# A change to a kernel

A Trainium2 kernel in raw Bass. Each change is traced through the code before it is run; then its result is given, and at the end why.

## The inputs

From the reference program:

~~~python
kernel_name = 'mk_conv_preact_d2_conv_nhwc512_r2_5e03ec'
_drawn_inputs = setup_inputs
def setup_inputs(seed: int=0):
    np.random.seed(seed)
    _w = jnp.asarray
    def _rec_inputs():
        import jax
        import jax.numpy as jnp
        _gk = jax.random.key(seed)
        x = -0.0003929 + 0.9999 * jax.random.normal(jax.random.fold_in(_gk, 1), (8, 32, 32, 256), jnp.float32)
        return x
    x = _rec_inputs()
    def _L0_conv_setup():
        import jax, jax.numpy as jnp
        import numpy as np
        DIM = 256
        NUM_HEADS = 8
        B, NW, W = (8, 32, 32)
        key = jax.random.key(seed)
        k1, k2, k3 = jax.random.split(key, 3)
        x = jax.random.normal(k1, (B, NW, W, DIM), dtype=jnp.float32)
        w_qkv = jax.random.normal(k2, (DIM, 3 * DIM), dtype=jnp.float32) * DIM ** (-0.5)
        w_proj = jax.random.normal(k3, (DIM, DIM), dtype=jnp.float32) * DIM ** (-0.5)
        b_proj = jnp.zeros((DIM,), dtype=jnp.float32)
        return {'x': x, 'w_qkv': w_qkv, 'w_proj': w_proj, 'b_proj': b_proj}
    _L0_conv_all = _L0_conv_setup()
    _L0_conv_in = {k: v for k, v in _L0_conv_all.items() if k in ('w_qkv', 'w_proj', 'b_proj')}
    del _L0_conv_all
    def _L1_conv_setup():
        import jax, jax.numpy as jnp
        import numpy as np
        key = jax.random.key(seed)
        k1, k2, k3, k4, k5 = jax.random.split(key, 5)
        B, H, W, C = (4, 32, 32, 256)
        ratio = 8
        d = C // ratio
        x = jax.random.normal(k1, (B, H, W, C), dtype=jnp.float32)
        Wq = jax.random.normal(k2, (C, d), dtype=jnp.float32) * np.sqrt(2.0 / C)
        Wk = jax.random.normal(k3, (C, d), dtype=jnp.float32) * np.sqrt(2.0 / C)
        Wv = jax.random.normal(k4, (C, C), dtype=jnp.float32) * np.sqrt(2.0 / C)
        gamma = jax.random.normal(k5, (1,), dtype=jnp.float32)
        return {'x': x, 'Wq': Wq, 'Wk': Wk, 'Wv': Wv, 'gamma': gamma}
    _L1_conv_all = _L1_conv_setup()
    _L1_conv_in = {k: v for k, v in _L1_conv_all.items() if k in ('Wq', 'Wk', 'Wv', 'gamma')}
    del _L1_conv_all
    return {'x': x, 'L0_conv_w_qkv': _L0_conv_in['w_qkv'], 'L0_conv_w_proj': _L0_conv_in['w_proj'], 'L0_conv_b_proj': _L0_conv_in['b_proj'], 'L1_conv_Wq': _L1_conv_in['Wq'], 'L1_conv_Wk': _L1_conv_in['Wk'], 'L1_conv_Wv': _L1_conv_in['Wv'], 'L1_conv_gamma': _L1_conv_in['gamma']}
def setup_inputs(seed=0):
    import zlib
    import numpy as np
    out = dict(_drawn_inputs(seed))
    spreads = {'L0_conv_b_proj': (0.0, 0.1)}
    factors = {}
    for name, (base, spread) in spreads.items():
        noise = np.random.default_rng([zlib.crc32(name.encode()), seed]).standard_normal(out[name].shape)
        drawn = base * np.exp(spread * noise) if base else spread * noise
        out[name] = jnp.asarray(drawn.astype(out[name].dtype))
    for name, factor in factors.items():
        out[name] = (out[name] * factor).astype(out[name].dtype)
    return out
~~~

## The kernel

This version passes the check below. Parts that the changes do not touch are left out, as marked.

~~~python
import concourse.bass as bass
from concourse import mybir
from contextlib import ExitStack
F32 = mybir.dt.float32
F16 = mybir.dt.float16
ALU = mybir.AluOpType
ACT = mybir.ActivationFunctionType
X = mybir.AxisListType.X
P = 128
IMAGES, TOKENS, CH = 8, 1024, 256
TILES = TOKENS // P
CT = CH // P
CHUNK = 512
CHUNKS = TOKENS // CHUNK
TPC = CHUNK // P
HEADS, DH = 8, 32
WIN = 32
GROUP = 8
DVE_HIGH = (1, 3, 4)
VCOL = CH + 2
EPS = 1e-5
ROW_SCALE = 2.0 ** 15
def nth(b, per, n):
    return b * per + n
def build(nc, x, w_qkv, w_proj, b_proj, wq1, wk1, wv1, gamma, ident_d, group_d, masks_d, out):
    x_v = x.rearrange("b (t y) w c -> b t (y w) c", t=TILES)
    out_v = out.rearrange("b (t y) w c -> b t (y w) c", t=TILES)
    with ExitStack() as ctx:
        def sb(name, shape, dt=F32):
            return ctx.enter_context(nc.sbuf_tensor(name, shape, dt))
        def sem(name):
            return ctx.enter_context(nc.semaphore(name))
        ident = sb("ident", [P, P])
        group_avg = sb("group_avg", [P, P])
        masks = sb("masks", [P, 2])
        bias = sb("bias", [P, CH])
# ... lines 37 to 52 left out
        xin = sb("xin", [P, TILES, CH])
        xb = sb("xb", [P, TILES, CH])
        x1 = sb("x1", [P, TILES, CH])
        a_xT = sb("a_xT", [P, CT, TOKENS])
        a_nh, a_nl = sb("a_nh", [P, CT, TOKENS], F16), sb("a_nl", [P, CT, TOKENS], F16)
# ... lines 58 to 69 left out
        b_nh, b_nl = sb("b_nh", [P, CT, TOKENS], F16), sb("b_nl", [P, CT, TOKENS], F16)
        b_xT = sb("b_xT", [P, CT, TOKENS])
# ... lines 72 to 83 left out
        norm = {k: dict(st=sb(k + "st", [P, CT, CHUNKS, 6]), mv=sb(k + "mv", [P, CT, 2]),
                        gm=sb(k + "gm", [P, CT]), d=sb(k + "d", [P, CT]), e=sb(k + "e", [P, CT]),
                        ve=sb(k + "ve", [P, CT]), r=sb(k + "r", [P, CT]), nb=sb(k + "nb", [P, CT])) for k in "ab"}
# ... lines 87 to 94 left out
        pa = ctx.enter_context(nc.psum_tensor("pa", [P, 4, CHUNK], F32))
        pb = ctx.enter_context(nc.psum_tensor("pb", [P, 4, CHUNK], F32))
# ... lines 97 to 115 left out
        a_v = sem("a_v")
# ... lines 117 to 136 left out
        b_v = sem("b_v")
# ... lines 138 to 149 left out
        b_pv = sem("b_pv")
        b_yinv = sem("b_yinv")
# ... lines 152 to 154 left out
        n_ = {k: {e: sem(f"{k}n_{e}") for e in (
            "tr",
            "xt",
            "bn",
            "mv",
            "gm",
            "gmc",
            "dev",
            "sq",
            "var",
            "gv",
            "ve",
            "r",
            "nb",
            "xn",
            "nh",
            "nl",
        )} for k in "ab"}
        bufs = {"a": dict(src=xin, xT=a_xT, nh=a_nh, nl=a_nl, ps=pa, col=384, **norm["a"], **{"s_" + k: v for k, v in n_["a"].items()}),
                "b": dict(src=x1, xT=b_xT, nh=b_nh, nl=b_nl, ps=pb, col=0, **norm["b"], **{"s_" + k: v for k, v in n_["b"].items()})}
        def after(eng, s, value):
            if not (isinstance(value, int) and value <= 0):
                eng.wait_ge(s, value)
        def all_steps(eng, first, second):
            def peeled(half, i):
                half(i, *(0 <= n < IMAGES for n in (i, i - 1, i + 1, i + 2)))
            for i in range(-1, 2):
                peeled(first, i)
                peeled(second, i)
# ... lines 184 to 189 left out
        def split3(out_ap, lhs, rhs, start=True, stop=True):
            (lh, ll), (rh, rl) = lhs, rhs
            nc.tensor.matmul(out_ap, lh, rh, start=start, stop=False)
            nc.tensor.matmul(out_ap, lh, rl, start=False, stop=False)
            return nc.tensor.matmul(out_ap, ll, rh, start=False, stop=stop)
        def last_image(b):
            return isinstance(b, int) and b == IMAGES - 1
        def result_bank(b, it):
            if last_image(b):
                it = it % 6
                return pa[:, it, :] if it < 4 else pb[:, it - 2, :]
            return pb[:, 2 + it % 2, :]
        def out_banks(g):
            return pa[:, 2 * g:2 * g + 2, :].rearrange("p a (n i us) -> p (a n) us i", i=4, us=8)
        def out_parts(part, g):
            return o_src.rearrange("p u s l g (n i) -> p l g n (u s) i", i=4)[:, part, g]
        def store_pair(eng, b, j):
            dst = out_v[b] if isinstance(b, int) else out_v[bass.ds(b, 1)].rearrange("o t p c -> (o t) p c")
            eng.wait_ge(b_y, nth(b, 8, 2 * j + 2))
            eng.nop(nofuse=True)
            eng.dma_start(dst[2 * j:2 * j + 2].rearrange("t p c -> p t c"), y[:, 2 * j:2 * j + 2, :]).then_inc(b_out[j], 16)
        block = ctx.enter_context(nc.Block())
        @block.sync
        def _(sp):
            sp.dma_start(ident[:], ident_d).then_inc(s_const, 16)
            def load(b):
                for c in range(CHUNKS):
                    after(sp, n_["a"]["tr"], nth(b, 4, 0))
                    sp.nop(nofuse=True)
                    after(sp, a_xb, nth(b, 1, 0))
                    sp.nop(nofuse=True)
                    src = x_v[b] if isinstance(b, int) else x_v[bass.ds(b, 1)].rearrange("o t p c -> (o t) p c")
                    sp.dma_start(xin[:, c * TPC:(c + 1) * TPC, :],
                                 src[c * TPC:(c + 1) * TPC].rearrange("t p c -> p t c")).then_inc(a_load[c], 16)
            def b_stacks(b):
                sp.wait_ge(b_qkl, nth(b, 2, 2))
                sp.nop(nofuse=True)
                after(sp, b_st, nth(b, 8, 0))
                sp.nop(nofuse=True)
                sp.dma_start(q_stack[0:64, :], qk_hl[0:64, :]).then_inc(b_stack, 16)
                sp.dma_start(k_stack[32:96, :], qk_hl[64:128, :]).then_inc(b_stack, 16)
                sp.dma_start(q_stack[64:96, :], qk_hl[0:32, :]).then_inc(b_stack, 16)
                sp.dma_start(k_stack[0:32, :], qk_hl[64:96, :]).then_inc(b_stack, 16)
            def a_regroup(b):
                sp.wait_ge(a_ol, nth(b, 2, 2))
                sp.nop(nofuse=True)
                after(sp, a_y, nth(b, 4, 0))
                sp.nop(nofuse=True)
                for r in range(4):
                    for s in range(4):
                        sp.dma_start(o_dst[32 * s:32 * s + 32, r], o_src[32 * r:32 * r + 32, :, s]).then_inc(a_ox, 16)
            def k_spread(b, c):
                sp.wait_ge(a_ke, nth(b, 4, 2 * c + 2))
                sp.nop(nofuse=True)
                after(sp, a_o, nth(b, 1, 0))
                sp.nop(nofuse=True)
                cols = slice(c * CHUNK, (c + 1) * CHUNK)
                for r in range(4):
                    rows = slice(32 * r, 32 * r + 32)
                    sp.dma_start(diag[rows, :, r, cols], qkT[rows, 2:4, cols]).then_inc(a_kd[c], 16)
            def p_spread(b, c):
                sp.wait_ge(a_pt, nth(b, 2, c + 1))
                sp.nop(nofuse=True)
                sp.wait_ge(a_s, nth(b, 2, 2))
                sp.nop(nofuse=True)
                for w in range(4):
                    rows = slice(32 * w, 32 * w + 32)
                    sp.dma_start(diag[rows, c, w, :], pT[rows, c, :]).then_inc(a_pd[c], 16)
            def first(i, b, o, m, f):
                if m: p_spread(i + 1, 0)
                if o: store_pair(sp, i - 1, 0)
                if m: p_spread(i + 1, 1)
                for j in (1, 2):
                    if o: store_pair(sp, i - 1, j)
            def second(i, b, o, m, f):
                more = f and not (isinstance(i, int) and i + 3 >= IMAGES)
                if m: a_regroup(i + 1)
                if more and not m: load(i + 3)
                if f: k_spread(i + 2, 0)
                if f: k_spread(i + 2, 1)
                if m: b_stacks(i + 1)
                if more and m: load(i + 3)
# ... lines 272 to 281 left out
        def _(pe):
            def transposes(k, b, jobs):
                u = bufs[k]
                for j in jobs:
                    c, ct = divmod(j, CT)
                    if k == "a":
                        bank = j
                        pe.wait_ge(a_load[c], nth(b, 16, 16))
                        after(pe, a_sub, nth(b, 2, 0))
                    else:
                        bank = 2 + j % 2
                        pe.wait_ge(a_x1, nth(b, 4, 2 * (c + 1)))
                        if j < 2:
                            after(pe, b_vl, nth(b, 4, j - 1))
                        else:
                            pe.wait_ge(u["s_xt"], nth(b, 4, j - 1))
                    for t in range(TPC):
                        last = nc.tensor.transpose(u["ps"][:, bank, t * P:(t + 1) * P],
                                                   u["src"][:, c * TPC + t, ct * P:(ct + 1) * P], ident[:])
                    last.then_inc(u["s_tr"], 1)
            def group_mean(k, b):
                u = bufs[k]
                pe.wait_ge(u["s_mv"], nth(b, 2, 2))
                nc.tensor.matmul(pb[:, 2, u["col"]:u["col"] + CT], group_avg[:], u["mv"][:, :, 0], start=True, stop=True).then_inc(u["s_gm"], 1)
            def group_var(k, b):
                u = bufs[k]
                pe.wait_ge(u["s_var"], nth(b, 1, 1))
                nc.tensor.matmul(pb[:, 3, u["col"]:u["col"] + CT], group_avg[:], u["e"][:], start=True, stop=True).then_inc(u["s_gv"], 1)
            def project_T(out_ap, wh, wl, cols, c, nh, nl):
                tok = slice(c * CHUNK, (c + 1) * CHUNK)
                for ct in range(CT):
                    last = split3(out_ap, (wh[:, ct, cols], wl[:, ct, cols]), (nh[:, ct, tok], nl[:, ct, tok]),
                                  start=(ct == 0), stop=(ct == CT - 1))
                return last
            def project(out_ap, lhs, wh, wl, cols):
                for ct in range(CT):
                    last = split3(out_ap, (lhs[0][:, ct], lhs[1][:, ct]), (wh[:, ct, cols], wl[:, ct, cols]),
                                  start=(ct == 0), stop=(ct == CT - 1))
                return last
            def a_project_qk(b, c, ds):
                for d in ds:
                    pe.wait_ge(n_["a"]["nl"], nth(b, 4, 2 * c + 2))
                    if c == 0:
                        after(pe, a_ol, nth(b, 2, 0))
                    elif d < 2:
                        pe.wait_ge(a_qe, nth(b, 4, d + 1))
                    elif isinstance(b, int) and b == 0:
                        pe.wait_ge(a_ke, nth(b, 4, d - 1))
                    else:
                        pe.wait_ge(a_x1, nth(b, 4, d - 3))
                    project_T(pa[:, d, :], wqkv_h, wqkv_l, slice(d * P, (d + 1) * P), c, a_nh, a_nl).then_inc(a_qk, 1)
            def a_project_v(b, js):
                for j in js:
# ... lines 335 to 338 left out
                    for t in range(2):
                        tok = slice((2 * j + t) * P, (2 * j + t + 1) * P)
                        last = project(pb[:, j % 2, t * CH:(t + 1) * CH], (a_nh[:, :, tok], a_nl[:, :, tok]),
                                       wqkv_h, wqkv_l, slice(2 * CH, 3 * CH))
                    last.then_inc(a_v, 1)
            def a_scores(b):
                pe.wait_ge(a_qe, nth(b, 4, 4))
# ... lines 346 to 359 left out
            def a_output(b, b_next, c):
                if c == 0:
                    pe.wait_ge(a_sub, nth(b, 2, 2))
                    pe.nop(nofuse=True)
                    if b_next:
                        pe.wait_ge(n_["a"]["xt"], nth(b, 4, 8))
                        pe.nop(nofuse=True)
                pe.wait_ge(a_pd[c], nth(b, 64, 64))
# ... lines 368 to 390 left out
            def b_project_qk(b, b_next, c):
                pe.wait_ge(n_["b"]["nl"], nth(b, 4, 2 * c + 2))
                if b_next:
                    pe.wait_ge(a_ve, nth(b, 4, 7 + c))
                else:
                    after(pe, b_exp, nth(b, 8, 0))
                project_T(pb[:, c, :], wqk1_h, wqk1_l, slice(0, P), c, b_nh, b_nl).then_inc(b_qk, 1)
            def b_project_v(b, f, js):
                for j in js:
                    if f and j == 0:
                        pe.wait_ge(n_["a"]["ve"], nth(b, 1, 3))
                    if j < 2:
                        after(pe, b_y, nth(b, 8, j - 1))
                    else:
                        pe.wait_ge(b_vl, nth(b, 4, j - 1))
                    for t in range(2):
                        tok = slice((2 * j + t) * P, (2 * j + t + 1) * P)
                        last = project(pb[:, 2 + j % 2, t * CH:(t + 1) * CH], (b_nh[:, :, tok], b_nl[:, :, tok]), wv1_h, wv1_l, slice(0, CH))
                    last.then_inc(b_v, 1)
            def b_energy(b, it, b_next):
                pe.wait_ge(b_stack, nth(b, 64, 64))
                if it == 0:
                    pe.wait_ge(b_qkl, nth(b, 2, 2))
                else:
                    pe.wait_ge(b_max, nth(b, 8, it))
                for c in range(CHUNKS):
                    last = nc.tensor.matmul(pb[:, c, :], k_stack[0:96, it * P:(it + 1) * P],
                                            q_stack[0:96, c * CHUNK:(c + 1) * CHUNK], start=True, stop=True)
                last.then_inc(b_s, 1)
            def b_max_rows(b):
                pe.wait_ge(b_mxl, nth(b, 1, 1))
                for it in range(TILES):
                    last = nc.tensor.matmul(pb[96:98, it // TPC, (it % TPC) * P:(it % TPC + 1) * P],
                                            max_hl[:, it, :], ident_h[:], start=True, stop=True)
                last.then_inc(b_row, 1)
            def b_energy_T(b, jt):
                if jt == 0:
                    pe.wait_ge(b_rows, nth(b, 1, 1))
                else:
                    pe.wait_ge(b_exp, nth(b, 8, jt))
                for c in range(CHUNKS):
                    last = nc.tensor.matmul(pb[:, c, :], q_stack[0:98, jt * P:(jt + 1) * P],
                                            k_stack[0:98, c * CHUNK:(c + 1) * CHUNK], start=True, stop=True)
                last.then_inc(b_st, 1)
            def b_output(b, it, b_next, jts=range(TILES)):
                if last_image(b):
                    pe.wait_ge(b_el, nth(b, 8, jts[-1] + 1))
                    if it >= 6:
                        pe.wait_ge(b_y, nth(b, 8, it - 5))
                elif jts[0] == 0:
                    pe.wait_ge(b_el, nth(b, 8, 8))
                    if it >= 2:
                        pe.wait_ge(b_y, nth(b, 8, it - 1))
                    else:
                        pe.wait_ge(b_vl, nth(b, 4, 4))
                rows = slice(it * P, (it + 1) * P)
                for jt in jts:
                    last = split3(result_bank(b, it)[:, 0:CH + 1], (e_h[:, jt, rows], e_l[:, jt, rows]),
                                  (v_h[:, jt, 0:CH + 1], v_l[:, jt, 0:CH + 1]), start=(jt == 0), stop=(jt == TILES - 1))
                if jts[-1] == TILES - 1:
                    last.then_inc(b_pv, 1)
            def first(i, b, o, m, f):
                for it in range(4):
                    if o and not last_image(i - 1): b_output(i - 1, it, b, range(0, 4))
                    if b and it == 1: b_energy(i, 0, m)
                    if f and it == 3: transposes("a", i + 2, range(4))
                    if o and not last_image(i - 1): b_output(i - 1, it, b, range(4, 8))
                    if b and it >= 1: b_energy(i, it, m)
                for it in range(4, 8):
                    if o and last_image(i - 1):
                        if it >= 6: b_output(i - 1, it, b)
                        continue
                    if o: b_output(i - 1, it, b, range(0, 4))
                    if m and it == 5: a_output(i + 1, f, 0)
                    if m and it == 6: a_output(i + 1, f, 1)
                    if b and it == 7: b_energy(i, it, m)
                    if o: b_output(i - 1, it, b, range(4, 8))
                    if b and it < 7: b_energy(i, it, m)
                    if f and it == 4: group_mean("a", i + 2)
                    if f and it == 5: group_var("a", i + 2)
            def outputs_behind(b, jts):
                for jt in jts:
                    if jt == 0:
                        pe.wait_ge(b_vl, nth(b, 4, 4))
                    for it in range(6):
                        b_output(b, it, False, (jt,))
            def second(i, b, o, m, f):
                if b: b_project_v(i, f, (0,))
                if b: b_max_rows(i)
                if b: b_project_v(i, f, (1,))
                if b: b_energy_T(i, 0)
                if b: b_project_v(i, f, (2,))
                if f: a_project_qk(i + 2, 0, (0,))
                if b: b_energy_T(i, 1)
                if f: a_project_qk(i + 2, 0, (1,))
                if b and not f: b_project_v(i, f, (3,))
                if b: b_energy_T(i, 2)
                if f: a_project_qk(i + 2, 0, (2, 3))
                if b: b_energy_T(i, 3)
                if f: a_project_qk(i + 2, 1, (0,))
                if last_image(i): outputs_behind(i, (0,))
                if b: b_energy_T(i, 4)
                if b and f: b_project_v(i, f, (3,))
                if last_image(i): outputs_behind(i, (1,))
                if f: a_project_qk(i + 2, 1, (1,))
                if b: b_energy_T(i, 5)
                if last_image(i): outputs_behind(i, (2,))
                if m: a_projection(i + 1, f, (0, 1))
                if b: b_energy_T(i, 6)
                if last_image(i): outputs_behind(i, (3,))
                if m: a_projection(i + 1, f, (2,))
                if m: transposes("b", i + 1, (0, 1))
                if m: a_projection(i + 1, f, (3,))
                if b: b_energy_T(i, 7)
                if last_image(i): outputs_behind(i, range(4, 8))
                if f: a_project_qk(i + 2, 1, (2,))
                if f: a_project_qk(i + 2, 1, (3,))
                if m: transposes("b", i + 1, (2, 3))
                for j in range(4):
                    if m and j == 2: group_var("b", i + 1)
                    if f: a_project_v(i + 2, (j,))
                    if m and j == 0: group_mean("b", i + 1)
                if f: a_scores(i + 2)
                for c in range(CHUNKS):
                    if m: b_project_qk(i + 1, f, c)
            pe.wait_ge(s_const, 80)
            pe.wait_ge(s_wmax, 1)
            nc.tensor.transpose(pb[0:5, 0, 0:P], wmax[:], ident[:]).then_inc(s_wmaxT, 1)
            pe.wait_ge(s_diag, 1)
            nc.tensor.matmul(pb[:, 1, 0:5], ones5[:], wmax_diag[:], start=True, stop=True).then_inc(s_unit_ps, 1)
            first(-2, False, False, False, True)
            pe.wait_ge(s_ready, 1)
# ... lines 523 to 528 left out
        def _(act):
            def copy_T(k, b, jobs):
                u = bufs[k]
                for j in jobs:
                    c, ct = divmod(j, CT)
                    act.wait_ge(u["s_tr"], nth(b, 4, j + 1))
                    if j == 0:
                        after(act, u["s_nl"], nth(b, 4, 0))
                    nc.scalar.activation(u["xT"][:, ct, c * CHUNK:(c + 1) * CHUNK], u["ps"][:, j if k == "a" else 2 + j % 2, :], ACT.Copy).then_inc(u["s_xt"], 1)
            def normalise(k, b, chunks=range(CHUNKS)):
                u = bufs[k]
                act.wait_ge(u["s_nb"], nth(b, 1, 1))
                for c in chunks:
                    for ct in range(CT):
                        v = u["xT"][:, ct, c * CHUNK:(c + 1) * CHUNK]
                        nc.scalar.activation(v, v, ACT.Identity,
                                             scale=u["r"][:, ct:ct + 1], bias=u["nb"][:, ct:ct + 1]).then_inc(u["s_xn"], 1)
            def a_copy_q(b, c):
                for d in range(2):
                    act.wait_ge(a_qk, nth(b, 8, 4 * c + d + 1))
                    after(act, a_s, nth(b, 2, 0))
                    nc.scalar.activation(qkT[:, d, c * CHUNK:(c + 1) * CHUNK], pa[:, d, :], ACT.Copy, scale=f_q[:, 0:1]).then_inc(a_qe, 1)
            def a_copy_v(b, js):
                for j in js:
                    act.wait_ge(a_v, nth(b, 4, j + 1))
                    after(act, a_o, nth(b, 1, 0))
                    nc.scalar.activation(v_tok[:, 2 * j:2 * j + 2, :].rearrange("p t n -> p (t n)"), pb[:, j % 2, :], ACT.Copy).then_inc(a_ve, 1)
            def a_exponential(b, c):
                act.wait_ge(a_sub, nth(b, 2, c + 1))
                nc.scalar.activation(s32[:, c, :], s32[:, c, :], ACT.Exp).then_inc(a_exp, 1)
            def a_out_high(b):
                act.wait_ge(a_o, nth(b, 1, 1))
                after(act, a_ox, nth(b, 256, 0))
                for g in range(2):
                    last = nc.scalar.activation(out_parts(0, g), out_banks(g), ACT.Copy)
                last.then_inc(a_oh, 1)
            def b_qk_high(b):
                for c in range(CHUNKS):
                    act.wait_ge(b_qk, nth(b, 2, c + 1))
                    nc.scalar.activation(qk_h[:, c * CHUNK:(c + 1) * CHUNK], pb[:, c, :], ACT.Copy).then_inc(b_qkh, 1)
            def b_v_high(b, js):
                for j in js:
                    act.wait_ge(b_v, nth(b, 4, j + 1))
                    after(act, b_pv, nth(b, 8, 0))
                    nc.scalar.activation(v_h[:, 2 * j:2 * j + 2, 0:CH], pb[:, 2 + j % 2, :].rearrange("p (t n) -> p t n", t=2), ACT.Copy).then_inc(b_vh, 1)
            def b_rows_in(b):
                act.wait_ge(b_row, nth(b, 1, 1))
                nc.scalar.activation(k_stack[96:98, :], pb[96:98, 0:2, :].rearrange("p a n -> p (a n)"), ACT.Copy).then_inc(b_rows, 1)
            def b_exponential(b, jt):
                act.wait_ge(b_st, nth(b, 8, jt + 1))
                after(act, b_el, nth(b, 8, jt - 1))
                src = pb[:, 0:2, :].rearrange("p a n -> p (a n)")
                if jt not in DVE_HIGH:
                    nc.scalar.activation(e_h[:, jt, :], src, ACT.Exp, scale=f_energy[:, 0:1])
                nc.scalar.activation(e32[:, jt % 2, :], src, ACT.Exp, scale=f_energy[:, 0:1]).then_inc(b_exp, 1)
            def first(i, b, o, m, f):
                if m: a_exponential(i + 1, 1)
                if f: copy_T("a", i + 2, range(4))
                if f: normalise("a", i + 2)
                if m: a_out_high(i + 1)
            def second(i, b, o, m, f):
                if b: b_v_high(i, (0,))
                if b: b_rows_in(i)
                if b: b_v_high(i, (1,))
                if b: b_exponential(i, 0)
                if o: store_pair(act, i - 1, 3)
                if b: b_exponential(i, 1)
                if b: b_v_high(i, (2,) if f else (2, 3))
                if b: b_exponential(i, 2)
                if f: a_copy_q(i + 2, 0)
                if b: b_exponential(i, 3)
                if b: b_exponential(i, 4)
                if b and f: b_v_high(i, (3,))
                if f: a_copy_q(i + 2, 1)
                for jt in range(5, 7):
                    if b: b_exponential(i, jt)
                if m: copy_T("b", i + 1, (0, 1))
                if b: b_exponential(i, 7)
                if m: copy_T("b", i + 1, (2, 3))
                if f: a_copy_v(i + 2, (0, 1, 2))
                if m: normalise("b", i + 1, (0,))
                if f: a_copy_v(i + 2, (3,))
                if m: normalise("b", i + 1, (1,))
                if m: b_qk_high(i + 1)
                if f: a_exponential(i + 2, 0)
            act.dma_start(wqkv_f, w_qkv.rearrange("(a p) n -> p a n", p=P)).then_inc(s_wqkv, 16)
            act.dma_start(wv1_f, wv1.rearrange("(a p) n -> p a n", p=P)).then_inc(s_wv1, 16)
            act.dma_start(group_avg[:], group_d).then_inc(s_const, 16)
            act.dma_start(masks[:], masks_d).then_inc(s_const, 16)
            act.dma_start(bias[:], b_proj.rearrange("(o n) -> o n", o=1).broadcast_to([P, CH])).then_inc(s_const, 16)
            act.dma_start(gam[:], gamma.rearrange("(o n) -> o n", o=1).broadcast_to([P, 1])).then_inc(s_const, 16)
            def weights_high(ns):
                for n in ns:
                    w, h, l, u = scaled[n]
                    nc.scalar.activation(h, w, ACT.Copy, scale=unit_inv[:, u:u + 1]).then_inc(s_high, 1)
            act.wait_ge(s_unit, 1)
            weights_high((0,))
            first(-2, False, False, False, True)
# ... lines 627 to 630 left out
        def _(dve):
            def stats(k, b, chunks=range(CHUNKS)):
                u = bufs[k]
                for c in chunks:
                    for ct in range(CT):
                        dve.wait_ge(u["s_xt"], nth(b, 4, c * CT + ct + 1))
                        nc.vector.bn_stats(u["st"][:, ct, c, :], u["xT"][:, ct, c * CHUNK:(c + 1) * CHUNK]).then_inc(u["s_bn"], 1)
                if chunks[-1] != CHUNKS - 1:
                    return
                dve.wait_ge(u["s_bn"], nth(b, 4, 4))
                dve.nop(nofuse=True)
                for ct in range(CT):
                    nc.vector.bn_aggr(u["mv"][:, ct, :], u["st"][:, ct].rearrange("p c s -> p (c s)")).then_inc(u["s_mv"], 1)
            def group_mean(k, b):
                u = bufs[k]
                dve.wait_ge(u["s_gm"], nth(b, 1, 1))
                nc.vector.tensor_scalar(u["gm"][:], pb[:, 2, u["col"]:u["col"] + CT], -1.0, None, ALU.mult).then_inc(u["s_gmc"], 1)
                dve.wait_ge(u["s_gmc"], nth(b, 1, 1))
                nc.vector.tensor_tensor(u["d"][:], u["mv"][:, :, 0], u["gm"][:], ALU.add).then_inc(u["s_dev"], 1)
                dve.wait_ge(u["s_dev"], nth(b, 1, 1))
                nc.vector.tensor_tensor(u["e"][:], u["d"][:], u["d"][:], ALU.mult).then_inc(u["s_sq"], 1)
                dve.wait_ge(u["s_sq"], nth(b, 1, 1))
                nc.vector.tensor_tensor(u["e"][:], u["e"][:], u["mv"][:, :, 1], ALU.add).then_inc(u["s_var"], 1)
            def group_scale(k, b):
                u = bufs[k]
                dve.wait_ge(u["s_gv"], nth(b, 1, 1))
                nc.vector.tensor_scalar(u["ve"][:], pb[:, 3, u["col"]:u["col"] + CT], EPS, None, ALU.add).then_inc(u["s_ve"], 1)
            def norm_high(k, b):
                u = bufs[k]
                for c in range(CHUNKS):
                    for ct in range(CT):
                        j = c * CT + ct
                        dve.wait_ge(u["s_xn"], nth(b, 4, j + 1))
                        after(dve, a_v if k == "a" else b_v, nth(b, 4, 0))
                        nc.vector.tensor_copy(u["nh"][:, ct, c * CHUNK:(c + 1) * CHUNK], u["xT"][:, ct, c * CHUNK:(c + 1) * CHUNK]).then_inc(u["s_nh"], 1)
            def a_copy_k(b, c):
                for d in range(2, 4):
                    dve.wait_ge(a_qk, nth(b, 8, 4 * c + d + 1))
                    after(dve, a_s, nth(b, 2, 0))
                    nc.vector.tensor_copy(qkT[:, d, c * CHUNK:(c + 1) * CHUNK], pa[:, d, :]).then_inc(a_ke, 1)
            def a_maximum(b, c):
                dve.wait_ge(a_s, nth(b, 2, c + 1))
                s = pa[:, 2 * c:2 * c + 2, :].rearrange("p a (n k) -> p (a n) k", k=WIN)
                nc.vector.tensor_reduce(a_rmax[:, c, :], s, X, ALU.max).then_inc(a_max, 1)
                dve.wait_ge(a_max, nth(b, 2, c + 1))
                if c == 0:
                    after(dve, a_ox, nth(b, 256, 0))
                nc.vector.tensor_tensor(s32[:, c, :].rearrange("p (n k) -> p n k", k=WIN), s,
                                        a_rmax[:, c, :].unsqueeze(2).broadcast_to([P, 32, WIN]), ALU.subtract).then_inc(a_sub, 1)
            def a_row_sum(b, c):
                dve.wait_ge(a_exp, nth(b, 2, c + 1))
                nc.vector.tensor_reduce(a_rsum[:, c, :], s32[:, c, :].rearrange("p (n k) -> p n k", k=WIN), X, ALU.add).then_inc(a_sum, 1)
                dve.wait_ge(a_sum, nth(b, 2, c + 1))
                nc.vector.reciprocal(a_rinv[:, c, :], a_rsum[:, c, :]).then_inc(a_inv, 1)
            def a_transpose(b, c):
                dve.wait_ge(a_prob, nth(b, 2, c + 1))
                after(dve, a_y, nth(b, 4, 0))
                nc.vector.transpose(pT[:, c, :], s32[:, c, :]).then_inc(a_pt, 1)
            def a_out_low(b, g):
                dve.wait_ge(a_oh, nth(b, 1, 1))
                nc.vector.tensor_tensor(out_parts(1, g), out_banks(g), out_parts(0, g), ALU.subtract).then_inc(a_ol, 1)
            def a_residual(b, js):
                dve.wait_ge(a_xb, nth(b, 1, 1))
                after(dve, n_["b"]["tr"], nth(b, 4, 0))
                for j in js:
                    after(dve, b_copy, nth(b, 4, j - 3))
                    dve.wait_ge(a_y, nth(b, 4, j + 1))
                    nc.vector.scalar_tensor_tensor(x1[:, 2 * j:2 * j + 2, :].rearrange("p t n -> p (t n)"), pa[:, 2 + j % 2, :], f_proj[:, 0:1],
                                                   xb[:, 2 * j:2 * j + 2, :].rearrange("p t n -> p (t n)"), ALU.mult, ALU.add).then_inc(a_x1, 1)
            def b_qk_low(b):
                after(dve, b_stack, nth(b, 64, 0))
                for c in range(CHUNKS):
                    dve.wait_ge(b_qkh, nth(b, 2, c + 1))
                    cols = slice(c * CHUNK, (c + 1) * CHUNK)
                    nc.vector.scalar_tensor_tensor(qk_hl[:, cols], qk_h[:, cols], masks[:, 0:1], pb[:, c, :],
                                                   ALU.mult, ALU.add).then_inc(b_qkl, 1)
            def b_v_low(b, js):
                for j in js:
                    dve.wait_ge(b_vh, nth(b, 4, j + 1))
                    nc.vector.tensor_tensor(v_l[:, 2 * j:2 * j + 2, 0:CH], pb[:, 2 + j % 2, :].rearrange("p (t n) -> p t n", t=2),
                                            v_h[:, 2 * j:2 * j + 2, 0:CH], ALU.subtract).then_inc(b_vl, 1)
            def b_maximum(b, it):
                dve.wait_ge(b_s, nth(b, 8, it + 1))
                nc.vector.tensor_reduce(max_neg[:, it:it + 1], pb[:, 0:2, :].rearrange("p a n -> p (a n)"),
                                        X, ALU.max, negate=True).then_inc(b_max, 1)
            def b_max_split(b):
                dve.wait_ge(b_max, nth(b, 8, 8))
                nc.vector.tensor_scalar(max_hl[:, :, 0], max_neg[:], 1.0 / ROW_SCALE, None, ALU.mult).then_inc(b_mxh, 1)
                dve.wait_ge(b_mxh, nth(b, 1, 1))
                nc.vector.scalar_tensor_tensor(max_hl[:, :, 1], max_neg[:], 1.0 / ROW_SCALE, max_hl[:, :, 0],
                                               ALU.mult, ALU.subtract).then_inc(b_mxl, 1)
            def b_exp_low(b, jt):
                dve.wait_ge(b_exp, nth(b, 8, jt + 1))
                if jt in DVE_HIGH:
                    nc.vector.tensor_copy(e_h[:, jt, :], e32[:, jt % 2, :]).then_inc(b_eh, 1)
                    dve.wait_ge(b_eh, nth(b, len(DVE_HIGH), DVE_HIGH.index(jt) + 1))
                nc.vector.tensor_tensor(e_l[:, jt, :], e32[:, jt % 2, :], e_h[:, jt, :], ALU.subtract).then_inc(b_el, 1)
            def b_result(b, it):
                dve.wait_ge(b_copy, nth(b, 4, it // 2 + 1))
                dve.wait_ge(b_pv, nth(b, 8, it + 1))
                nc.vector.reciprocal(y_inv[:, it:it + 1], result_bank(b, it)[:, CH:CH + 1]).then_inc(b_yinv, 1)
                dve.wait_ge(b_yinv, nth(b, 8, it + 1))
                nc.vector.tensor_tensor(y_fac[:, it:it + 1], y_inv[:, it:it + 1], f_out[:, 0:1], ALU.mult).then_inc(b_yfac, 1)
                dve.wait_ge(b_yfac, nth(b, 8, it + 1))
                nc.vector.scalar_tensor_tensor(y[:, it, :], result_bank(b, it)[:, 0:CH], y_fac[:, it:it + 1], y[:, it, :],
                                               ALU.mult, ALU.add).then_inc(b_y, 1)
            def first(i, b, o, m, f):
                if m: a_row_sum(i + 1, 0)
                if m: a_maximum(i + 1, 1)
                if o: b_result(i - 1, 0)
                if m: a_transpose(i + 1, 0)
                if b: b_maximum(i, 0)
                if m: a_row_sum(i + 1, 1)
                if o: b_result(i - 1, 1)
                if b: b_maximum(i, 1)
                if m: a_transpose(i + 1, 1)
                if b: b_maximum(i, 2)
                if o: b_result(i - 1, 2)
                if b: b_maximum(i, 3)
                if o: b_result(i - 1, 3)
                if f: stats("a", i + 2)
                if b: b_maximum(i, 4)
                if f: group_mean("a", i + 2)
                if o: b_result(i - 1, 4)
                if b: b_maximum(i, 5)
                if f: group_scale("a", i + 2)
                if o: b_result(i - 1, 5)
                if b: b_maximum(i, 6)
                if f: norm_high("a", i + 2)
                if o: b_result(i - 1, 6)
                if b: b_maximum(i, 7)
                if b: b_max_split(i)
                if o: b_result(i - 1, 7)
            def second(i, b, o, m, f):
                if m: a_out_low(i + 1, 0)
                if b: b_v_low(i, (0,))
                if m: a_out_low(i + 1, 1)
                if b: b_v_low(i, (1,))
                if b: b_exp_low(i, 0)
                if b: b_v_low(i, (2,))
                if b: b_exp_low(i, 1)
                if b and not f: b_v_low(i, (3,))
                if b: b_exp_low(i, 2)
                if f: a_copy_k(i + 2, 0)
                if b: b_exp_low(i, 3)
                if b: b_exp_low(i, 4)
                if b and f: b_v_low(i, (3,))
                if m: a_residual(i + 1, (0,))
                if b: b_exp_low(i, 5)
                if m: a_residual(i + 1, (1, 2))
                if b: b_exp_low(i, 6)
                if m: a_residual(i + 1, (3,))
                if m: stats("b", i + 1, (0,))
                if f: a_copy_k(i + 2, 1)
                if m: stats("b", i + 1, (1,))
                if m: group_mean("b", i + 1)
                if b: b_exp_low(i, 7)
                if m: group_scale("b", i + 1)
                if m: norm_high("b", i + 1)
                if f: a_maximum(i + 2, 0)
                if m: b_qk_low(i + 1)
            chain = [0]
            def link(ins):
                chain[0] += 1
                ins.then_inc(s_chain, 1)
                dve.wait_ge(s_chain, chain[0])
            for n, w, landed, count in ((0, wqkv_f, s_wqkv, 16), (1, wp_f, s_wp, 16), (2, wqk1_f[:, :, 0:32], s_wqk1, 64),
                                        (3, wqk1_f[:, :, 64:96], s_wqk1, 64), (4, wv1_f, s_wv1, 16)):
# ... lines 799 to 803 left out
            dve.wait_ge(s_wmaxT, 1)
            link(nc.vector.tensor_reduce(wmax_all[:], pb[0:5, 0, 0:P], X, ALU.max))
            link(nc.vector.tensor_scalar(wmax_all[:], wmax_all[:], 1e-30, 2.0, ALU.max, ALU.mult))
            link(nc.vector.memset(ones5[:], 1.0))
            nc.vector.tensor_scalar(wmax_diag[:], ident[0:5, 0:5], wmax_all[:, 0:1], None, ALU.mult).then_inc(s_diag, 1)
            dve.wait_ge(s_unit_ps, 1)
            link(nc.vector.tensor_copy(unit[:], pb[:, 1, 0:5]))
# ... lines 811 to 815 left out
            def weights_low(ns):
                for n in ns:
                    w, h, l, u = scaled[n]
                    dve.wait_ge(s_high, n + 1)
                    nc.vector.scalar_tensor_tensor(l, w, unit_inv[:, u:u + 1], h, ALU.mult, ALU.subtract).then_inc(s_ready, 1)
            weights_low((0,))
            first(-2, False, False, False, True)
            weights_low(range(1, 5))
            second(-2, False, False, False, True)
            all_steps(dve, first, second)
        @block.gpsimd
        def _(pool):
            def rstd(k, b):
                u = bufs[k]
                pool.wait_ge(u["s_ve"], nth(b, 1, 1))
                nc.gpsimd.tensor_tensor(u["r"][:], u["ve"][:], minus_half[:], ALU.pow).then_inc(u["s_r"], 1)
                pool.wait_ge(u["s_r"], nth(b, 1, 1))
                nc.gpsimd.tensor_tensor(u["nb"][:], u["gm"][:], u["r"][:], ALU.mult).then_inc(u["s_nb"], 1)
            def norm_low(k, b):
                u = bufs[k]
                for c in range(CHUNKS):
                    for ct in range(CT):
                        j = c * CT + ct
                        cols = slice(c * CHUNK, (c + 1) * CHUNK)
                        pool.wait_ge(u["s_nh"], nth(b, 4, j + 1))
                        nc.gpsimd.tensor_tensor(u["nl"][:, ct, cols], u["xT"][:, ct, cols], u["nh"][:, ct, cols], ALU.subtract).then_inc(u["s_nl"], 1)
            def add_bias(b):
                for c in range(CHUNKS):
                    pool.wait_ge(a_load[c], nth(b, 16, 16))
                after(pool, a_x1, nth(b, 4, 0))
                nc.gpsimd.tensor_tensor(xb[:], xin[:], bias[:].unsqueeze(1).broadcast_to([P, TILES, CH]), ALU.add).then_inc(a_xb, 1)
            def a_probabilities(b, c):
                pool.wait_ge(a_inv, nth(b, 2, c + 1))
                v = s32[:, c, :].rearrange("p (n k) -> p n k", k=WIN)
                nc.gpsimd.tensor_tensor(v, v, a_rinv[:, c, :].unsqueeze(2).broadcast_to([P, 32, WIN]), ALU.mult).then_inc(a_prob, 1)
            def b_keep(b, j):
                pool.wait_ge(a_x1, nth(b, 4, j + 1))
                after(pool, b_out[j], nth(b, 16, 0))
                pool.nop(nofuse=True)
                nc.gpsimd.tensor_copy(y[:, 2 * j:2 * j + 2, :], x1[:, 2 * j:2 * j + 2, :]).then_inc(b_copy, 1)
            def first(i, b, o, m, f):
                if m: a_probabilities(i + 1, 0)
                if m: a_probabilities(i + 1, 1)
                if b: b_keep(i, 0)
                if f: rstd("a", i + 2)
                if f: norm_low("a", i + 2)
                for j in (1, 2):
                    if b: b_keep(i, j)
            def second(i, b, o, m, f):
                if b: b_keep(i, 3)
                if f: add_bias(i + 2)
                if m: rstd("b", i + 1)
                if m: norm_low("b", i + 1)
            nc.gpsimd.memset(q_stack[96:128, :], ROW_SCALE).then_inc(s_pool, 1)
            pool.wait_ge(s_pool, 1)
            nc.gpsimd.memset(k_stack[96:128, :], 0.0).then_inc(s_pool, 1)
            pool.wait_ge(s_pool, 2)
            nc.gpsimd.memset(v_h[:, :, CH:VCOL], 1.0).then_inc(s_pool, 1)
            nc.gpsimd.memset(v_l[:, :, CH:VCOL], 0.0).then_inc(s_pool, 1)
            nc.gpsimd.memset(minus_half[:], -0.5).then_inc(s_pool, 1)
            nc.gpsimd.memset(diag[:], 0.0).then_inc(s_pool, 1)
            pool.wait_ge(s_pool, 6)
            pool.wait_ge(s_const, 80)
            first(-2, False, False, False, True)
            second(-2, False, False, False, True)
            all_steps(pool, first, second)
_INS = ["x", "L0_conv_w_qkv", "L0_conv_w_proj", "L0_conv_b_proj", "L1_conv_Wq", "L1_conv_Wk", "L1_conv_Wv", "L1_conv_gamma"]
def kernel(**inputs):
# ... lines 884 to 896 left out
    args = [nc.dram_tensor(name, a.shape, _mybir.dt.from_np(a.dtype), kind="ExternalInput").ap() for name, a in arrays.items()]
    out = nc.dram_tensor("out_0", (IMAGES, 32, 32, CH), _mybir.dt.float32, kind="ExternalOutput").ap()
# ... lines 899 to 902 left out
~~~

## The check

Each version is built for the chip and then run in the instruction-level simulator with its race detector on. The run must end, and the outputs must be finite and agree with the reference within bounds. A version can fail by a data race, a semaphore race, a deadlock, NaN or inf, wrong values, a read of memory that it has not written, or a refusal by the build. The simulator fills memory that was never written with NaN and refuses most reads of bytes that still belong to an earlier tile. The race detector takes semaphore waits and drains, with what follows from them, as order. Queue order serves between TensorE's matmuls and transposes, except in the row-tile case below; on another engine it does not order a compute instruction's write after an earlier compute instruction's read, whatever the distance. It also counts as data races, when nothing orders them, two engines on one PSUM bank and 32-partition quadrant, reads included; two matmuls from different row tiles of one tiling mode into one bank and quadrant; and two Pool instructions in which different Q7 cores both read or both write the same 16 partitions, the cores being counted from each operand's start partition. A wait on an engine's compute instruction covers its earlier compute instructions. Most reads of SBUF or PSUM bytes last written under another tensor's name are refused, padding included.

## Change 1, to the kernel above

~~~diff
--- before.py
+++ after.py
@@ -170,8 +170,8 @@
             "nh",
             "nl",
         )} for k in "ab"}
-        bufs = {"a": dict(src=xin, xT=a_xT, nh=a_nh, nl=a_nl, ps=pa, col=384, **norm["a"], **{"s_" + k: v for k, v in n_["a"].items()}),
-                "b": dict(src=x1, xT=b_xT, nh=b_nh, nl=b_nl, ps=pb, col=0, **norm["b"], **{"s_" + k: v for k, v in n_["b"].items()})}
+        bufs = {"a": dict(src=xin, xT=a_xT, nh=a_nh, nl=a_nl, ps=pa, col=384, mean=3, var=2, **norm["a"], **{"s_" + k: v for k, v in n_["a"].items()}),
+                "b": dict(src=x1, xT=b_xT, nh=b_nh, nl=b_nl, ps=pb, col=0, mean=2, var=3, **norm["b"], **{"s_" + k: v for k, v in n_["b"].items()})}
         def after(eng, s, value):
             if not (isinstance(value, int) and value <= 0):
                 eng.wait_ge(s, value)
@@ -302,11 +302,11 @@
             def group_mean(k, b):
                 u = bufs[k]
                 pe.wait_ge(u["s_mv"], nth(b, 2, 2))
-                nc.tensor.matmul(pb[:, 2, u["col"]:u["col"] + CT], group_avg[:], u["mv"][:, :, 0], start=True, stop=True).then_inc(u["s_gm"], 1)
+                nc.tensor.matmul(pb[:, u["mean"], u["col"]:u["col"] + CT], group_avg[:], u["mv"][:, :, 0], start=True, stop=True).then_inc(u["s_gm"], 1)
             def group_var(k, b):
                 u = bufs[k]
                 pe.wait_ge(u["s_var"], nth(b, 1, 1))
-                nc.tensor.matmul(pb[:, 3, u["col"]:u["col"] + CT], group_avg[:], u["e"][:], start=True, stop=True).then_inc(u["s_gv"], 1)
+                nc.tensor.matmul(pb[:, u["var"], u["col"]:u["col"] + CT], group_avg[:], u["e"][:], start=True, stop=True).then_inc(u["s_gv"], 1)
             def project_T(out_ap, wh, wl, cols, c, nh, nl):
                 tok = slice(c * CHUNK, (c + 1) * CHUNK)
                 for ct in range(CT):
@@ -452,10 +452,10 @@
             def first(i, b, o, m, f):
                 for it in range(4):
                     if o and not last_image(i - 1): b_output(i - 1, it, b, range(0, 4))
-                    if b and it == 1: b_energy(i, 0, m)
                     if f and it == 3: transposes("a", i + 2, range(4))
+                    if b and it == 2: b_energy(i, 1, m)
                     if o and not last_image(i - 1): b_output(i - 1, it, b, range(4, 8))
-                    if b and it >= 1: b_energy(i, it, m)
+                    if b and it >= 1: b_energy(i, (0, 2, 3)[it - 1], m)
                 for it in range(4, 8):
                     if o and last_image(i - 1):
                         if it >= 6: b_output(i - 1, it, b)
@@ -466,8 +466,8 @@
                     if b and it == 7: b_energy(i, it, m)
                     if o: b_output(i - 1, it, b, range(4, 8))
                     if b and it < 7: b_energy(i, it, m)
-                    if f and it == 4: group_mean("a", i + 2)
-                    if f and it == 5: group_var("a", i + 2)
+                    if f and it == 5: group_mean("a", i + 2)
+                    if f and it == 6: group_var("a", i + 2)
             def outputs_behind(b, jts):
                 for jt in jts:
                     if jt == 0:
@@ -538,9 +538,14 @@
             def normalise(k, b, chunks=range(CHUNKS)):
                 u = bufs[k]
                 act.wait_ge(u["s_nb"], nth(b, 1, 1))
+                if k == "a":
+                    after(act, a_v, nth(b, 4, 0))
                 for c in chunks:
                     for ct in range(CT):
                         v = u["xT"][:, ct, c * CHUNK:(c + 1) * CHUNK]
+                        if k == "a":
+                            nc.scalar.activation(u["nh"][:, ct, c * CHUNK:(c + 1) * CHUNK], v, ACT.Identity,
+                                                 scale=u["r"][:, ct:ct + 1], bias=u["nb"][:, ct:ct + 1]).then_inc(u["s_nh"], 1)
                         nc.scalar.activation(v, v, ACT.Identity,
                                              scale=u["r"][:, ct:ct + 1], bias=u["nb"][:, ct:ct + 1]).then_inc(u["s_xn"], 1)
             def a_copy_q(b, c):
@@ -584,8 +589,8 @@
             def first(i, b, o, m, f):
                 if m: a_exponential(i + 1, 1)
                 if f: copy_T("a", i + 2, range(4))
+                if m: a_out_high(i + 1)
                 if f: normalise("a", i + 2)
-                if m: a_out_high(i + 1)
             def second(i, b, o, m, f):
                 if b: b_v_high(i, (0,))
                 if b: b_rows_in(i)
@@ -644,7 +649,7 @@
             def group_mean(k, b):
                 u = bufs[k]
                 dve.wait_ge(u["s_gm"], nth(b, 1, 1))
-                nc.vector.tensor_scalar(u["gm"][:], pb[:, 2, u["col"]:u["col"] + CT], -1.0, None, ALU.mult).then_inc(u["s_gmc"], 1)
+                nc.vector.tensor_scalar(u["gm"][:], pb[:, u["mean"], u["col"]:u["col"] + CT], -1.0, None, ALU.mult).then_inc(u["s_gmc"], 1)
                 dve.wait_ge(u["s_gmc"], nth(b, 1, 1))
                 nc.vector.tensor_tensor(u["d"][:], u["mv"][:, :, 0], u["gm"][:], ALU.add).then_inc(u["s_dev"], 1)
                 dve.wait_ge(u["s_dev"], nth(b, 1, 1))
@@ -654,15 +659,17 @@
             def group_scale(k, b):
                 u = bufs[k]
                 dve.wait_ge(u["s_gv"], nth(b, 1, 1))
-                nc.vector.tensor_scalar(u["ve"][:], pb[:, 3, u["col"]:u["col"] + CT], EPS, None, ALU.add).then_inc(u["s_ve"], 1)
-            def norm_high(k, b):
-                u = bufs[k]
+                nc.vector.tensor_scalar(u["ve"][:], pb[:, u["var"], u["col"]:u["col"] + CT], EPS, None, ALU.add).then_inc(u["s_ve"], 1)
+            def b_norm_split(b):
                 for c in range(CHUNKS):
                     for ct in range(CT):
                         j = c * CT + ct
-                        dve.wait_ge(u["s_xn"], nth(b, 4, j + 1))
-                        after(dve, a_v if k == "a" else b_v, nth(b, 4, 0))
-                        nc.vector.tensor_copy(u["nh"][:, ct, c * CHUNK:(c + 1) * CHUNK], u["xT"][:, ct, c * CHUNK:(c + 1) * CHUNK]).then_inc(u["s_nh"], 1)
+                        cols = slice(c * CHUNK, (c + 1) * CHUNK)
+                        dve.wait_ge(n_["b"]["xn"], nth(b, 4, j + 1))
+                        after(dve, b_v, nth(b, 4, 0))
+                        nc.vector.tensor_copy(b_nh[:, ct, cols], b_xT[:, ct, cols]).then_inc(n_["b"]["nh"], 1)
+                        dve.wait_ge(n_["b"]["nh"], nth(b, 4, j + 1))
+                        nc.vector.tensor_tensor(b_nl[:, ct, cols], b_xT[:, ct, cols], b_nh[:, ct, cols], ALU.subtract).then_inc(n_["b"]["nl"], 1)
             def a_copy_k(b, c):
                 for d in range(2, 4):
                     dve.wait_ge(a_qk, nth(b, 8, 4 * c + d + 1))
@@ -735,28 +742,27 @@
                 nc.vector.scalar_tensor_tensor(y[:, it, :], result_bank(b, it)[:, 0:CH], y_fac[:, it:it + 1], y[:, it, :],
                                                ALU.mult, ALU.add).then_inc(b_y, 1)
             def first(i, b, o, m, f):
-                if m: a_row_sum(i + 1, 0)
                 if m: a_maximum(i + 1, 1)
                 if o: b_result(i - 1, 0)
-                if m: a_transpose(i + 1, 0)
+                if m: a_row_sum(i + 1, 0)
                 if b: b_maximum(i, 0)
-                if m: a_row_sum(i + 1, 1)
                 if o: b_result(i - 1, 1)
                 if b: b_maximum(i, 1)
-                if m: a_transpose(i + 1, 1)
+                if m: a_row_sum(i + 1, 1)
                 if b: b_maximum(i, 2)
+                if m: a_transpose(i + 1, 0)
                 if o: b_result(i - 1, 2)
                 if b: b_maximum(i, 3)
+                if m: a_transpose(i + 1, 1)
                 if o: b_result(i - 1, 3)
                 if f: stats("a", i + 2)
                 if b: b_maximum(i, 4)
-                if f: group_mean("a", i + 2)
                 if o: b_result(i - 1, 4)
                 if b: b_maximum(i, 5)
-                if f: group_scale("a", i + 2)
+                if f: group_mean("a", i + 2)
                 if o: b_result(i - 1, 5)
                 if b: b_maximum(i, 6)
-                if f: norm_high("a", i + 2)
+                if f: group_scale("a", i + 2)
                 if o: b_result(i - 1, 6)
                 if b: b_maximum(i, 7)
                 if b: b_max_split(i)
@@ -786,7 +792,7 @@
                 if m: group_mean("b", i + 1)
                 if b: b_exp_low(i, 7)
                 if m: group_scale("b", i + 1)
-                if m: norm_high("b", i + 1)
+                if m: b_norm_split(i + 1)
                 if f: a_maximum(i + 2, 0)
                 if m: b_qk_low(i + 1)
             chain = [0]
@@ -831,14 +837,16 @@
                 nc.gpsimd.tensor_tensor(u["r"][:], u["ve"][:], minus_half[:], ALU.pow).then_inc(u["s_r"], 1)
                 pool.wait_ge(u["s_r"], nth(b, 1, 1))
                 nc.gpsimd.tensor_tensor(u["nb"][:], u["gm"][:], u["r"][:], ALU.mult).then_inc(u["s_nb"], 1)
-            def norm_low(k, b):
-                u = bufs[k]
+            def a_norm_low(b):
                 for c in range(CHUNKS):
                     for ct in range(CT):
                         j = c * CT + ct
                         cols = slice(c * CHUNK, (c + 1) * CHUNK)
-                        pool.wait_ge(u["s_nh"], nth(b, 4, j + 1))
-                        nc.gpsimd.tensor_tensor(u["nl"][:, ct, cols], u["xT"][:, ct, cols], u["nh"][:, ct, cols], ALU.subtract).then_inc(u["s_nl"], 1)
+                        pool.wait_ge(n_["a"]["nh"], nth(b, 4, j + 1))
+                        pool.nop(nofuse=True)
+                        pool.wait_ge(n_["a"]["xn"], nth(b, 4, j + 1))
+                        pool.nop(nofuse=True)
+                        nc.gpsimd.tensor_tensor(a_nl[:, ct, cols], a_xT[:, ct, cols], a_nh[:, ct, cols], ALU.subtract).then_inc(n_["a"]["nl"], 1)
             def add_bias(b):
                 for c in range(CHUNKS):
                     pool.wait_ge(a_load[c], nth(b, 16, 16))
@@ -858,14 +866,13 @@
                 if m: a_probabilities(i + 1, 1)
                 if b: b_keep(i, 0)
                 if f: rstd("a", i + 2)
-                if f: norm_low("a", i + 2)
+                if f: a_norm_low(i + 2)
                 for j in (1, 2):
                     if b: b_keep(i, j)
             def second(i, b, o, m, f):
                 if b: b_keep(i, 3)
                 if f: add_bias(i + 2)
                 if m: rstd("b", i + 1)
-                if m: norm_low("b", i + 1)
             nc.gpsimd.memset(q_stack[96:128, :], ROW_SCALE).then_inc(s_pool, 1)
             pool.wait_ge(s_pool, 1)
             nc.gpsimd.memset(k_stack[96:128, :], 0.0).then_inc(s_pool, 1)
~~~

### Trace

1. The hunks, in order.
   - `bufs` gains `mean`/`var`: "a" uses pb banks 3 and 2, "b" uses 2 and 3.
   - PE `group_mean`/`group_var` take the bank from those keys.
   - PE `first`: `b_energy` runs 0 at it=1, 1 before the second half of output 2, then 2 and 3. The "a" `group_mean`/`group_var` move to it=5 and it=6.
   - ACT `normalise`: for "a", it waits on `a_v`, then writes `nh` from `v` and increments `s_nh` before the in-place activation on `v`.
   - ACT `first`: `a_out_high` now precedes `normalise`.
   - DVE `group_mean`/`group_scale` read the new banks. `norm_high` is replaced by `b_norm_split`, which writes `b_nh` and `b_nl`.
   - DVE `first` is reordered; `second` calls `b_norm_split`.
   - Pool `norm_low` becomes `a_norm_low`, waiting on `nh` and `xn`. The "b" call is gone.

2. Banks, middle trip. Does "a" `group_mean` in pb bank 3 meet a DVE access? PE at it=5 has issued output 5 into bank 2 + 5 % 2 = 3, after `b_y` >= 8b+4, so `b_result` 3 is finished with bank 3. DVE then runs `b_maximum` 5, `group_mean` and `b_result` 5. `group_mean` waits `s_gm`, so the read of result 5 follows the mean matmul. Output 5 is already closed, so cleared written-bits do it no harm, and columns 384 and 385 lie outside 0..256. The `s_gm` wait closes this.

3. `group_var` in bank 2 at it=6 follows output 6 in bank 2. DVE runs `group_scale`, waiting `s_gv`, before `b_result` 6. `b_result` 4 is covered by `b_y` >= 8b+5 at output 6. In the next phase `b_project_v` j=0 waits `n_["a"]["ve"]`, the `group_scale` read. The earlier bank-3 read by `group_mean` is on the same DVE queue before it and so covered. No conflict.

4. Energy order. Can PE and DVE lock? PE does outputs 0 and 1, energy 0, the first half of output 2 (`b_y` >= 1), energy 1 (`b_max` >= 1), the rest of output 2, energy 2 (`b_max` >= 2), output 3 (`b_y` >= 2), then energy 3. DVE does result 0, maximum 0, result 1, maximum 1, maximum 2, result 2, maximum 3, result 3. Each DVE need is met by PE work whose own waits name earlier DVE items. `b_max` counts still rise one per `it`. Output 2 is interrupted by energy 1, but that writes banks 0 and 1, so the accumulation in bank 2 stands. No cycle.

5. DVE transposes and softmax. `a_maximum(i+1, 1)` now comes first and waits `a_s` = 2, already issued in `second`. `a_row_sum` 0 waits `a_exp`. `a_transpose` 0 waits `a_prob`, which Pool produces after `a_inv`. `p_spread` and then `a_output` at it=5 need `a_pt`, which DVE reaches before `b_maximum` 4. No cycle in the printed lines; `a_output` is partly left out.

6. ACT order. `a_out_high` waits `a_o`, from `a_output` c=1 at PE it=6. Nothing PE needs before that comes from `normalise`: `group_mean` waits `s_mv` from DVE, and `s_xt` comes from `copy_T`, which still runs earlier. No deadlock here.

7. "b" split on DVE. The copy to `b_nh` waits `xn` and `b_v` of the preceding image. The subtract waits `nh` at j+1 and increments `nl`. PE reads of old `b_nl` are also covered by `b_v`, since the V projection follows the QK projection on PE. `copy_T("b")` waits `s_nl`, which now covers both DVE reads of `b_xT`. Subtract output in F16 from F32 and F16 SBUF operands is the same form Pool used. Clean.

8. Increments for "a": `s_nh` receives four from ACT per image, and Pool waits j+1 on it and on `xn`. After those waits Pool computes `a_nl` as normalised `a_xT` minus `a_nh`. `a_nh` is affine(`v`) rounded to F16, with the same scale and bias, so values agree. `a_v` >= 4b before the write covers PE reads of the old `a_nh`. Pool's old reads of it preceded `nl`, which PE waited on. Clean.

9. The two adjacent ACT instructions in `normalise("a")`. First trip, image 0, c=0, ct=0:
   - the first activation reads `v` = `a_xT[:, 0, 0:512]`, writes `a_nh[:, 0, 0:512]` and increments `s_nh`;
   - the second is `nc.scalar.activation(v, v, ACT.Identity, ...)`, which writes the same 512 columns of `a_xT`.

   Does anything order that write after the first one's read? Between them there is no `act.wait_ge`. The only waits are `s_nb` and the `a_v` wait, both ahead of the loop, and for image 0 `after` drops the `a_v` wait. `s_nh` is waited on only by Pool. Pool's nops and its `xn` wait lie downstream of both and order nothing back into ACT.

10. Could ScalarE queue order serve? The Trainium skill's ScalarE page says back-to-back ACTIVATEs overlap by about 93 ns. Its PSUM page calls the queue strict FIFO, which concerns issue and not completion of the earlier read. The check counts queue order between TensorE's matmuls and transposes, row tiles apart; on another engine it does not take it to order a compute instruction's write after an earlier compute instruction's read. The pair is therefore unordered in all four (c, ct) trips of each image: columns 0:512 and 512:1024 for ct 0 and 1.

11. Did the earlier form have this pair? Formerly, in `normalise`, only the in-place activation touched `v` on ACT. The reading copy to `nh` was on DVE behind `s_xn`, and the next `copy_T` waited `s_nl`. The `b_exponential` pair reads the same PSUM twice and writes different tensors, so it gives no precedent for a write behind a read.

12. Is anything met earlier? In the prologue `first(-2, ...)`, PE transposes, ACT copies, DVE takes statistics, PE forms mean and variance, and Pool forms `r` and `nb`, each behind its semaphore. The first `normalise("a", 0)` pair comes next. The bank and queue reorderings closed in steps 2 to 6. The forecast is a data race on `a_xT` in ScalarE, present on every schedule since no wait lies between the two instructions. Values would probably be right if the race were ignored.

Verdict before the run: it fails with a data race (chance of passing: 6 in 100).

### Result

The version passed the check. It also gave the right result on a Trainium2 chip.

## Why change 1 passed

A near version failed with a data race:

~~~text
PsumBankConflict: PSUM bank conflict (core 0): PE WRITE(pb) and the earlier DVE READ(pb) both use PSUM bank 6, partitions 0-31, and nothing orders them: the earlier instruction is DVE instruction #199 and engine PE is only synchronized with DVE instructions through #198.
Prior Instruction I-6236 : DVE Reciprocal wait:S[b_pv]>=5 out=[dt.float32@y_inv_set+4:[[8, 128], [1, 1]]] in=[dt.float32@pb_set+1280:[[2048, 128], [1, 1]]]  update:S[b_yinv]++1
[cut]
~~~

From that version to this one:

~~~diff
--- before.py
+++ after.py
@@ -171,6 +171,6 @@
             "nl",
         )} for k in "ab"}
-        bufs = {"a": dict(src=xin, xT=a_xT, nh=a_nh, nl=a_nl, ps=pa, col=384, **norm["a"], **{"s_" + k: v for k, v in n_["a"].items()}),
-                "b": dict(src=x1, xT=b_xT, nh=b_nh, nl=b_nl, ps=pb, col=0, **norm["b"], **{"s_" + k: v for k, v in n_["b"].items()})}
+        bufs = {"a": dict(src=xin, xT=a_xT, nh=a_nh, nl=a_nl, ps=pa, col=384, mean=3, var=2, **norm["a"], **{"s_" + k: v for k, v in n_["a"].items()}),
+                "b": dict(src=x1, xT=b_xT, nh=b_nh, nl=b_nl, ps=pb, col=0, mean=2, var=3, **norm["b"], **{"s_" + k: v for k, v in n_["b"].items()})}
         def after(eng, s, value):
             if not (isinstance(value, int) and value <= 0):
@@ -303,9 +303,9 @@
                 u = bufs[k]
                 pe.wait_ge(u["s_mv"], nth(b, 2, 2))
-                nc.tensor.matmul(pb[:, 2, u["col"]:u["col"] + CT], group_avg[:], u["mv"][:, :, 0], start=True, stop=True).then_inc(u["s_gm"], 1)
+                nc.tensor.matmul(pb[:, u["mean"], u["col"]:u["col"] + CT], group_avg[:], u["mv"][:, :, 0], start=True, stop=True).then_inc(u["s_gm"], 1)
             def group_var(k, b):
                 u = bufs[k]
                 pe.wait_ge(u["s_var"], nth(b, 1, 1))
-                nc.tensor.matmul(pb[:, 3, u["col"]:u["col"] + CT], group_avg[:], u["e"][:], start=True, stop=True).then_inc(u["s_gv"], 1)
+                nc.tensor.matmul(pb[:, u["var"], u["col"]:u["col"] + CT], group_avg[:], u["e"][:], start=True, stop=True).then_inc(u["s_gv"], 1)
             def project_T(out_ap, wh, wl, cols, c, nh, nl):
                 tok = slice(c * CHUNK, (c + 1) * CHUNK)
@@ -650,5 +650,5 @@
                 u = bufs[k]
                 dve.wait_ge(u["s_gm"], nth(b, 1, 1))
-                nc.vector.tensor_scalar(u["gm"][:], pb[:, 2, u["col"]:u["col"] + CT], -1.0, None, ALU.mult).then_inc(u["s_gmc"], 1)
+                nc.vector.tensor_scalar(u["gm"][:], pb[:, u["mean"], u["col"]:u["col"] + CT], -1.0, None, ALU.mult).then_inc(u["s_gmc"], 1)
                 dve.wait_ge(u["s_gmc"], nth(b, 1, 1))
                 nc.vector.tensor_tensor(u["d"][:], u["mv"][:, :, 0], u["gm"][:], ALU.add).then_inc(u["s_dev"], 1)
@@ -660,5 +660,5 @@
                 u = bufs[k]
                 dve.wait_ge(u["s_gv"], nth(b, 1, 1))
-                nc.vector.tensor_scalar(u["ve"][:], pb[:, 3, u["col"]:u["col"] + CT], EPS, None, ALU.add).then_inc(u["s_ve"], 1)
+                nc.vector.tensor_scalar(u["ve"][:], pb[:, u["var"], u["col"]:u["col"] + CT], EPS, None, ALU.add).then_inc(u["s_ve"], 1)
             def b_norm_split(b):
                 for c in range(CHUNKS):
~~~

The tightest place is the "a" `group_mean` matmul after output 5. There PE has waited `b_y` >= 8b+4, and energy 5 waited `b_max` >= 8b+5. Both points precede `b_result` 4 on DVE, and `s_mv` comes from the earlier `stats`.

`mean=3` puts the matmul in the bank last read by `b_result` 3, which `b_y` covers. `var=2` follows output 6, whose wait of 8b+5 covers `b_result` 4.

The near version wrote the mean into `pb` bank 2. The message's Reciprocal waits `b_pv` >= 5 and reads offset 1280 = 2·512+256: `b_result` 4, bank 2. DVE #198 is then likely `b_maximum` 4. The PE write is likely that matmul; the message does not name it. The variance in bank 3 would likewise meet `b_result` 5 (not run). In the original kernel, mean at it=4 and variance at it=5 had matching parity with `b_y` >= 8b+3 and 8b+4.

The rule is the check's, and the skill's PSUM page has it too: two engines on one bank and quadrant need an order.

The ACT pair passes, likely because the second instruction itself reads the whole of `v`, in the same pattern, before overwriting it. No run isolates this.

The trace in hindsight. Step 9 quoted the pair and the missing wait correctly but considered only the second instruction's write. Step 10 called the pair unordered, and step 12 went wrong in taking that for a race that the check reports on every schedule. They treated the second `nc.scalar.activation(v, v, ACT.Identity, ...)` as a bare write behind the first activation's read. It also reads exactly the same `v` through the same access pattern, so each element is read again before it is overwritten. That was printed and was never weighed. The check's wording about a write after an earlier read does favour the trace's reading, and the passing run contradicts it for this in-place pair; the exact treatment is inferred.

Step 10 also used the 93 ns overlap of ACTIVATEs as evidence of a hazard, although an overlap in strict FIFO with equal element order does not by itself show that the write overtakes the earlier read.

Steps 2 and 3 recount correctly: waits of 8b+4 and 8b+5, banks 3 and 2. They closed the real risk, without noting that the opposite bank assignment would be unordered.

To carry over. When a PSUM matmul moves to a later point between alternating output banks, recheck for its bank which consumer the latest `b_y` and `b_max` waits cover. For a ScalarE in-place rewrite behind a read of the identical pattern, weigh its own read before forecasting a race.
